# A change to a kernel

A Trainium2 kernel in raw Bass. Each change is traced through the code before it is run; then its result is given, and at the end why.

## The inputs

From the reference program:

~~~python
kernel_name = 'mk_perceiver_d2_seqx_r4_81c5ff'
~~~

The reference program's inputs, by name, type and shape:

~~~text
x: float32 [16, 64, 256]
ctx_1024: float32 [16, 1601, 256]
mask_BxS2_if0: int32 [16, 1601]
L0_xattn_Wk: float32 [256, 256]
L0_xattn_bk: float32 [256]
L0_xattn_Wv: float32 [256, 256]
L0_xattn_bv: float32 [256]
L0_xattn_Wq: float32 [256, 256]
L0_xattn_bq: float32 [256]
L0_xattn_Woff: float32 [80, 256]
L0_xattn_boff: float32 [80]
L0_xattn_Wo: float32 [256, 256]
L0_xattn_bo: float32 [256]
L0_attn_Wq: float32 [256, 256]
L0_attn_bq: float32 [256]
L0_attn_Wk: float32 [256, 256]
L0_attn_bk: float32 [256]
L0_attn_Wv: float32 [256, 256]
L0_attn_bv: float32 [256]
L0_attn_Wo: float32 [256, 256]
L0_attn_bo: float32 [256]
L0_attn_layerscale: float32 [256]
L0_ffn_router_scale: float32 [256]
L0_ffn_router_w: float32 [256, 8]
L0_ffn_gating_w: float32 [8, 2, 512, 256]
L0_ffn_linear_w: float32 [8, 512, 256]
L0_ffn_per_expert_scale: float32 [8]
L1_xattn_Wq: float32 [256, 1024]
L1_xattn_Wk: float32 [256, 1024]
L1_xattn_Wv: float32 [256, 1024]
L1_xattn_Wk_ip: float32 [256, 1024]
L1_xattn_Wv_ip: float32 [256, 1024]
L1_xattn_Wo: float32 [1024, 256]
L1_xattn_bo: float32 [256]
L1_attn_in_proj_w: float32 [512, 256]
L1_attn_conv_w: float32 [256, 4]
L1_attn_conv_b: float32 [256]
L1_attn_x_proj_w: float32 [33, 256]
L1_attn_A_log: float32 [256, 16]
L1_attn_D_param: float32 [256]
L1_attn_out_proj_w: float32 [256, 256]
L1_ffn_router_w: float32 [32, 256]
L1_ffn_router_bias: float32 [32]
L1_ffn_gate_w: float32 [32, 128, 256]
L1_ffn_up_w: float32 [32, 128, 256]
L1_ffn_down_w: float32 [32, 256, 128]
L1_ffn_sgate_w: float32 [512, 256]
L1_ffn_sup_w: float32 [512, 256]
L1_ffn_sdown_w: float32 [256, 512]
~~~

## The kernel

This version passes the check below. Parts that the changes do not touch are left out, as marked.

~~~python
import math
from contextlib import ExitStack
import concourse.bass as bass
from concourse import mybir
ALU = mybir.AluOpType
ACT = mybir.ActivationFunctionType
F32 = mybir.dt.float32
F32R = mybir.dt.float32r
I32 = mybir.dt.int32
AX = mybir.AxisListType.X
BANK = 512
P = 128
D = 256
C = D // P
NB, S = 16, 64
T = NB * S
NT = T // P
M = 1601
EPS = 1e-5
H0, HD0, NK = 16, 16, 5
PAIRS0 = H0 // 2
PK = PAIRS0 * NK
LOW, HIGH = 96, 1569
WN = LOW + M - HIGH
NWIN = 13
MPAD = NWIN * WN
# ... lines 27 to 37 left out
NS, KC = 16, 4
NPAR = 2 * NS + 1
E1, TOP1 = 32, 4
GROUPS = E1 // HC
SMALL = {}
# ... lines 43 to 45 left out
    ("boff", PK), ("bq", C), ("bk", C), ("rscale", C), ("pes", E0), ("rw0", C * E0),
    ("convw", C * KC), ("convb", C), ("alog", C * NS), ("dpar", C), ("rw1", C * E1), ("rb1", E1),
):
# ... lines 49 to 57 stand in the diff
    return ap.unsqueeze(dim).broadcast(dim, n)
def small(k, name):
    a, n = SMALL[name] if name in SMALL else EARLY[name]
    return (k.small if name in SMALL else k.early)[:, a:a + n]
# ... lines 62 to 68 left out
def norm_stage(nc, k, tag, clear=False, load=None):
    with ExitStack() as ctx:
        stats = ctx.enter_context(nc.sbuf_tensor(f"stats_{tag}", [P, NT, 6], F32))
        moments = ctx.enter_context(nc.sbuf_tensor(f"moments_{tag}", [P, NT, 2], F32))
        var_eps = ctx.enter_context(nc.sbuf_tensor(f"var_eps_{tag}", [P, NT], F32))
        rstd = ctx.enter_context(nc.sbuf_tensor(f"rstd_{tag}", [P, NT], F32))
        xn = ctx.enter_context(nc.sbuf_tensor(f"xn_{tag}", [P, NT, D], F32))
        turned = ctx.enter_context(nc.psum_tensor(f"turned_{tag}", [P, NT, BANK], F32))
        stats_done = ctx.enter_context(nc.semaphore(f"stats_done_{tag}"))
        moments_done = ctx.enter_context(nc.semaphore(f"moments_done_{tag}"))
        eps_added = ctx.enter_context(nc.semaphore(f"eps_added_{tag}"))
        rstd_done = ctx.enter_context(nc.semaphore(f"rstd_done_{tag}"))
        normed = ctx.enter_context(nc.semaphore(f"normed_{tag}"))
        tile_turned = ctx.enter_context(nc.semaphore(f"tile_turned_{tag}"))
        block = ctx.enter_context(nc.Block())
        if clear:
            @block.sync
            def _(sp):
                clear_semaphores(nc, sp)
        if load is not None:
            @block.sync
            def _(sp):
                load(sp)
# ... lines 92 to 105 left out
        def _(pool):
            pool.wait_ge(eps_added, 1)
            nc.gpsimd.tensor_tensor(rstd[:], var_eps[:], k.minus_half[:, 0:1].broadcast_to([P, NT]),
                                    ALU.pow).then_inc(rstd_done, 1)
        @block.tensor
        def _(pe):
            for t in range(NT):
                pe.wait_ge(normed, t + 1)
                for c in range(C):
                    last = nc.tensor.transpose(turned[:, t, c * P:(c + 1) * P], xn[:, t, c * P:(c + 1) * P], k.ident)
                last.then_inc(tile_turned, 1)
        @block.scalar
        def _(act):
            for t in range(NT):
                act.wait_ge(tile_turned, t + 1)
                nc.scalar.activation(k.h_t[:, :, t * P:(t + 1) * P],
                                     turned[:, t, 0:D].rearrange("p (c n) -> p c n", c=C), ACT.Copy)
def load_stage(nc, k, src):
    with ExitStack() as ctx:
# ... lines 125 to 136 left out
        block = ctx.enter_context(nc.Block())
        @block.sync
        def _(sp):
            sp.dma_start(mask_i[:], src["mask"]).then_inc(mask_in, 16)
            sp.dma_start(k.x[:], src["x"].rearrange("(t p) d -> p t d", p=P)).then_inc(rest_in, 16)
            sp.dma_start(k.small[:], src["small"]).then_inc(small_in, 16)
            sp.dma_start(k.rows[:], src["rows"]).then_inc(rest_in, 16)
            sp.dma_start(k.early[:], src["early"]).then_inc(rest_in, 16)
            sp.dma_start(k.bo1[:], src["bo1"]).then_inc(rest_in, 16)
            sp.wait_ge(rest_in, 64)
# ... lines 147 to 164 left out
        def _(pe):
            pe.wait_ge(len_step, 4)
            pe.wait_ge(consts_set, 1)
            nc.tensor.matmul(spread[:], k.ones[0:NB, :], diag[:], start=True, stop=True).then_inc(len_spread, 1)
def positions_stage(nc, k, src):
    with ExitStack() as ctx:
        def sb(name, shape, dt=F32):
            return ctx.enter_context(nc.sbuf_tensor(name, shape, dt))
        def sem(name):
            return ctx.enter_context(nc.semaphore(name))
# ... lines 175 to 188 left out
        side_done = sem("row_step")
        flag_summed = sem("flag_summed")
        block = ctx.enter_context(nc.Block())
# ... lines 192 to 197 stand in the diff
            for e in range(C):
                for g in range(2):
                    for c in range(C):
# ... lines 201 to 213 left out
            nc.tensor.matmul(flag_ps[:], far_any[:], k.ones[:, 0:1], start=True, stop=True).then_inc(flag_summed, 1)
        @block.scalar
        def _(act):
            for e in range(C):
                for g in range(2):
                    act.wait_ge(q_done, 2 * e + g + 1)
                    nc.scalar.activation(k.q0[:, e, g * 512:(g + 1) * 512], q_ps[:, e, g, :], ACT.Identity,
                                         bias=small(k, "bq")[:, e:e + 1]).then_inc(q_kept, 1)
        @block.vector
        def _(dve):
            def rep(ap):
                return ap.unsqueeze(1).broadcast_to([P, NB, PK])
# ... lines 226 to 273 left out
def near_attention(nc, k, src, ctx):
    def sb(name, shape, dt=F32):
        return ctx.enter_context(nc.sbuf_tensor(name, shape, dt))
    def ps(name, shape):
        return ctx.enter_context(nc.psum_tensor(name, shape, F32))
    def sem(name):
        return ctx.enter_context(nc.semaphore(name))
    wk, wv, w_in = k.wk0, k.wv0, k.wkv0_in
# ... lines 282 to 288 left out
    turned = sb("turned0", [P, 2, 512])
# ... lines 290 to 295 left out
    attn = sb("attn0", [P, PK])
    kept = sb("kept", [P, C, 2, S])
    kv_ps = ps("kv_ps", [P, 512])
    s_ps = ps("s_ps", [P, 2, 512])
    w_ps = ps("w_ps", [P, 2, 512])
    o_ps = ps("o_ps", [P, C, P])
    win_in = [sem(f"win_in{s}") for s in range(2)]
    kv_done, kv_kept, q_masked = sem("kv_done"), sem("kv_kept"), sem("q_masked")
    scored, dist_done, dist_abs, tent_done = sem("scored"), sem("dist_done"), sem("dist_abs"), sem("tent_done")
# ... lines 305 to 308 left out
    SOFT = 4
# ... lines 310 to 313 left out
    block = ctx.enter_context(nc.Block())
# ... lines 315 to 342 left out
            nc.tensor.matmul(kv_ps[:, C * WN:C * WN + D], k.ones[0:1, :], k.row("bv0"), start=False,
                             stop=True).then_inc(kv_done, 1)
# ... lines 345 to 502 left out
def far_attention(nc, k, src):
    with ExitStack() as ctx:
        def sb(name, shape, dt=F32):
            return ctx.enter_context(nc.sbuf_tensor(f"far_{name}", shape, dt))
        def ps(name, shape):
            return ctx.enter_context(nc.psum_tensor(f"far_{name}", shape, F32))
        def sem(name):
            return ctx.enter_context(nc.semaphore(f"far_{name}"))
        wk, wv, w_in = k.wk0, k.wv0, k.wkv0_in
# ... lines 512 to 516 left out
        turned = sb("turned", [P, 2, 512])
        part, score, shifted, weight, attn = (sb(n, [P, PK]) for n in ("part", "score", "shifted", "weight", "attn"))
        top, total, inv = (sb(n, [P, PAIRS0]) for n in ("top", "total", "inv"))
        kept, out_part, out_sum = sb("kept", [P, C, 2, S]), sb("out_part", [P, C, S]), sb("out_sum", [P, C, S])
        k_ps, v_ps, s_ps = ps("k_ps", [P, C, WN]), ps("v_ps", [P, D]), ps("s_ps", [P, 2, BANK])
        w_ps, o_ps = ps("w_ps", [P, 2, BANK]), ps("o_ps", [P, C, P])
        win_in, win2_in = sem("win_in"), sem("win2_in")
        k_done, k_kept, q_masked, scored = sem("k_done"), sem("k_kept"), sem("q_masked"), sem("scored")
# ... lines 525 to 527 left out
        attn_done, v_done, v_kept, dist2, dist2_abs, tent2_done = (
            sem(n) for n in ("attn_done", "v_done", "v_kept", "dist2", "dist2_abs", "tent2_done"))
        share_done, turned_done, turned_kept, out_done, masked, out_step, out_added, batch_out = (
            sem(n) for n in ("share_done", "turned_done", "turned_kept", "out_done", "masked", "out_step",
                             "out_added", "batch_out"))
        block = ctx.enter_context(nc.Block())
# ... lines 534 to 573 left out
                    nc.tensor.matmul(v_ps[:], k.ones[0:1, :], k.row("bv0"), start=False, stop=True).then_inc(v_done, 1)
# ... lines 575 to 639 left out
        def _(dve):
# ... lines 641 to 648 left out
            with dve.Fori(0, NB) as b:
                def scores(j, n):
# ... lines 651 to 662 left out
                def outputs(j, n):
# ... lines 664 to 669 left out
                    nc.vector.tensor_tensor(
                        kept[:], o_ps[:].rearrange("p c (r q) -> p c r q", r=2),
                        small(k, "mask2").unsqueeze(1).unsqueeze(3).broadcast_to([P, C, 2, S]),
                        ALU.mult).then_inc(masked, 1)
                    dve.wait_ge(masked, n + 2)
                    nc.vector.tensor_tensor(out_part[:], kept[:, :, 0, :], kept[:, :, 1, :],
                                            ALU.add).then_inc(out_step, 1)
                    dve.wait_ge(out_step, n + 1)
                    dve.wait_ge(out_added, n + (b + 1))
                    nc.vector.tensor_tensor(out_sum[:], out_sum[:], out_part[:], ALU.add).then_inc(out_added, 1)
                windows(dve, b, scores)
                at = b * 5
                dve.wait_ge(score_done, b * (NWIN + 1) + (NWIN + 1))
                nc.vector.tensor_reduce(top[:], paired(score), AX, ALU.max).then_inc(soft, 1)
                dve.wait_ge(soft, at + 1)
                nc.vector.tensor_tensor(paired(shifted), paired(score), by_pair(top), ALU.subtract).then_inc(shift, 1)
# ... lines 686 to 688 left out
                nc.vector.tensor_reduce(total[:], paired(weight), AX, ALU.add).then_inc(soft, 1)
                dve.wait_ge(soft, at + 2)
                nc.vector.reciprocal(inv[:], total[:]).then_inc(soft, 1)
                dve.wait_ge(soft, at + 3)
# ... lines 693 to 696 left out
                nc.vector.tensor_copy(k.ctx_t[:, :, bass.ds(b * S, S)], out_sum[:]).then_inc(soft, 1)
                dve.wait_ge(soft, at + 5)
                nc.vector.memset(out_sum[:], 0.0).then_inc(out_added, 1)
def local_attention(nc, k, src):
    far = nc.values_load(k.far_count[0:1, 0:1], min_val=0, max_val=1 << 23)
    with nc.If(far < 1):
        with ExitStack() as ctx:
# ... lines 704 to 733 stand in the diff
        block = ctx.enter_context(nc.Block())
        @block.sync
        def _(sp):
            sp.dma_start(out.rearrange("(t p) d -> p t d", p=P), k.x[:]).then_inc(stored, 16)
            sp.wait_ge(stored, 16)
def self_attention(nc, k, src):
# ... lines 740 to 881 stand in the diff
    with ExitStack() as ctx:
        def sb(name, shape, dt=F32):
            return ctx.enter_context(nc.sbuf_tensor(f"{name}_r{layer}", shape, dt))
        def sem(name):
            return ctx.enter_context(nc.semaphore(f"{name}_r{layer}"))
# ... lines 887 to 896 left out
        squared, w_scaled, logits_done = sem("squared"), sem("w_scaled"), sem("logits_done")
        rms_in, rms_done, step, shift_done, exp_done = (sem(x) for x in ("rms_in", "rms_done", "step", "shift", "exp"))
        padded, maxed, cut, marked_done = sem("padded"), sem("maxed"), sem("cut"), sem("marked")
        block = ctx.enter_context(nc.Block())
        @block.scalar
        def _(act):
            if layer == 0:
                nc.scalar.activation(square[:], k.h_t[:], ACT.Square).then_inc(squared, 1)
            experts_w.first_hi(act, k.h_t)
            act.wait_ge(shift_done, 1)
            nc.scalar.activation(weight[:], shifted[:], ACT.Exp).then_inc(exp_done, 1)
        @block.gpsimd
        def _(pool):
            experts_w.first_lo(pool)
            if layer == 0:
                pool.wait_ge(rms_in, 1)
                nc.gpsimd.tensor_tensor(rms[:], mean_sq[:], k.minus_half[:, 0:1].broadcast_to([P, NT]),
                                        ALU.pow).then_inc(rms_done, 1)
# ... lines 915 to 998 left out
        def sb(name, shape, dt=F32):
            return scope.enter_context(nc.sbuf_tensor(f"{name}_w{layer}", shape, dt))
        def sem(name):
            return scope.enter_context(nc.semaphore(f"{name}_w{layer}"))
# ... lines 1003 to 1008 left out
        self.h_t = [sb(f"h_{part}", [P, C, T], F32R) for part in ("hi", "lo")]
# ... lines 1010 to 1064 left out
        def sb(name, shape, dt=F32):
            return ctx.enter_context(nc.sbuf_tensor(f"{name}_e{layer}", shape, dt))
        def parts(name, shape):
            return [sb(f"{name}_hi", shape, F32R), sb(f"{name}_lo", shape, F32R)]
        def bank(name, n):
            return [ctx.enter_context(nc.psum_tensor(f"{name}{j}_e{layer}", [P, BANK], F32)) for j in range(n)]
        def sem(name):
            return ctx.enter_context(nc.semaphore(f"{name}_e{layer}"))
# ... lines 1073 to 1075 left out
        g_ps, u_ps, y_ps = bank("g_ps", 2), bank("u_ps", 2), bank("y_ps", 4)
        up_done, gate_done, y_done = sem("up_done"), sem("gate_done"), sem("y_done")
        gated = sem("gated")
        hidden_hi = sem("hidden_hi")
        hidden_split = sem("hidden_split")
        x_added = sem("x_added")
        first_added = sem("first_added")
        block = ctx.enter_context(nc.Block())
# ... lines 1084 to 1088 left out
        def _(sp):
            with sp.Fori(1, GROUPS_ALL) as g:
                sp.wait_ge(w.up_split, g * C)
                w.load(sp, g)
            if then is not None:
                then.load_first(sp)
# ... lines 1095 to 1228 left out
        self.i, self.each, self.split_each, self.at, self.splits = i, uses_per_tile // 2, splits_per_tile, at, splits
    def place(self, back=0):
        at = self.at - back
# ... lines 1232 to 1240 left out
    half = (M + 1) // 2
# ... lines 1242 to 1259 left out
        def sb(name, shape, dt=F32):
            return scope.enter_context(nc.sbuf_tensor(name, shape, dt))
        self.nc, self.src = nc, src
# ... lines 1263 to 1280 left out
def cross_attention(nc, k, src, first):
# ... lines 1282 to 1284 left out
    SCALE = HD1 ** -0.5
    TXT_EVEN = TXT + TXT % 2
    with ExitStack() as ctx:
        def sb(name, shape, dt=F32):
            return ctx.enter_context(nc.sbuf_tensor(name, shape, dt))
        def ps(name, shape):
            return ctx.enter_context(nc.psum_tensor(name, shape, F32))
        def sem(name):
            return ctx.enter_context(nc.semaphore(name))
        staged, wk, wq = first.staged, first.wk, first.wq
        wo = first.w_shared[:].rearrange("p (h d) -> p h d", h=PAIRS1)
# ... lines 1296 to 1303 left out
        bias = [sb(f"bias1{s}", [P, 2]) for s in range(2)]
# ... lines 1305 to 1307 left out
        ot = sb("ot1", [P, 4, P])
        head_out = sb("head_out", [P, PAIRS1, P])
        s_ps = ps("s1_ps", [P, 4, BANK])
        t_ps = [ps(f"t1_ps{j}", [P, BANK]) for j in range(2)]
        txt_ps, img_ps = ps("txt_ps", [P, BANK]), ps("img_ps", [P, BANK])
        wq_in, wk_in, wv_in, wo_in = first.wq_in, first.wk_in, sem("wv1_in"), sem("wo1_in")
        queried, projected = sem("queried"), sem("projected")
        piece_in, hi_done, ct_split, cn_split = first.piece_in, first.hi_done, first.ct_split, sem("cn_split")
        scored, topped, bias_done, exp_done = sem("scored1"), sem("topped1"), sem("bias1_done"), sem("exp1_done")
# ... lines 1317 to 1322 left out
        block = ctx.enter_context(nc.Block())
# ... lines 1324 to 1426 left out
            def turn(ring, g):
                bank = use(ring, True)
                for j in range(1 if g == 0 else 4):
                    blk = 0 if g == 0 else 4 * (g - 1) + j
                    first, width = (0, TXT) if g == 0 else (TXT + blk * IBLK, IBLK)
                    last = nc.tensor.transpose(t_ps[bank][0:width, j * P:(j + 1) * P],
                                               prob[:, first:first + width], k.ident)
                last.then_inc(t_done[bank], 1)
# ... lines 1435 to 1526 left out
        def keep(eng, copy, ring, out, rows=P, cols=BANK):
# ... lines 1528 to 1530 left out
        def keep_hi(act, ring, out, rows=P, cols=BANK):
# ... lines 1532 to 1534 left out
        def keep_lo(dve, ring, out, hi, rows=P, cols=BANK):
# ... lines 1536 to 1647 left out
def scan_layer(nc, k, src):
    HALF = T // 2
    HB = NB // 2
    with ExitStack() as outer:
        def keep(name, shape, dt=F32):
# ... lines 1653 to 1661 left out
        gated = keep("gated_y", [P, C, T])
        w_out_in = outer.enter_context(nc.semaphore("w_out_in"))
        with ExitStack() as ctx:
# ... lines 1665 to 1667 left out
            ps = ctx.enter_context(nc.psum_tensor("xz_ps", [P, 2 * C, 2, BANK], F32))
            proj_in = ctx.enter_context(nc.semaphore("proj_in"))
            projected = ctx.enter_context(nc.semaphore("projected"))
# ... lines 1671 to 1675 left out
            def _(sp):
                sp.dma_start(w_in_proj[:], src["win"]).then_inc(proj_in, 16)
                sp.dma_start(w_out[:], src["wout"]).then_inc(w_out_in, 16)
# ... lines 1679 to 1721 left out
        with ExitStack() as ctx:
# ... lines 1723 to 1733 left out
            exp_done = ctx.enter_context(nc.semaphore("exp_a_done"))
# ... lines 1735 to 1737 left out
            def _(sp):
                sp.dma_start(w_par[:], src["wpar"]).then_inc(par_in, 16)
# ... lines 1740 to 1784 left out
            def sb(name, shape):
                return ctx.enter_context(nc.sbuf_tensor(name, shape, F32))
            def sem(name):
                return ctx.enter_context(nc.semaphore(name))
# ... lines 1789 to 1901 left out
        with ExitStack() as ctx:
            o_ps = ctx.enter_context(nc.psum_tensor("scan_o_ps", [P, NT, BANK], F32))
            o_done = ctx.enter_context(nc.semaphore("scan_o_done"))
            block = ctx.enter_context(nc.Block())
            @block.tensor
            def _(pe):
                pe.wait_ge(w_out_in, 16)
                for t in range(NT):
                    for c in range(C):
                        last = nc.tensor.matmul(o_ps[:, t, 0:D], gated[:, c, t * P:(t + 1) * P], w_out[:, c, :],
                                                start=c == 0, stop=c == C - 1)
                    last.then_inc(o_done, 1)
            @block.vector
            def _(dve):
                for t in range(NT):
                    dve.wait_ge(o_done, t + 1)
                    nc.vector.tensor_tensor(k.x[:, t, :], k.x[:, t, :], o_ps[:, t, 0:D], ALU.add)
def perceiver_program(nc, src, out):
    with ExitStack() as ctx:
        k = Chip()
        def sb(name, shape, dt=F32, scope=ctx):
            return scope.enter_context(nc.sbuf_tensor(name, shape, dt))
        k.x = sb("x_sb", [P, NT, D])
        k.h_t = sb("h_t", [P, C, T])
        k.small = sb("small", [P, SMALL_N])
        k.ident = small(k, "ident")
        k.ones = sb("ones", [P, P])
        k.minus_half = sb("minus_half", [P, 1])
        k.log_s = sb("log_s", [P, 1])
        k.length = sb("length", [P, NB])
        k.far_count = sb("far_count", [1, 1], I32)
        k.combine = sb("combine", [P, NT, E1])
        k.bo1 = sb("bo1", [1, D])
        with ExitStack() as attentions:
# ... lines 1936 to 1941 stand in the diff
                k.pos = sb("pos", [P, NB + 1, PK], scope=local)
                k.ctx_t = sb("ctx_out_t", [P, C, T], scope=local)
                k.wq0, k.woff0 = sb("wq0", [P, C, D], scope=local), sb("woff0", [P, C, 2, PK], scope=local)
                k.wk0, k.wv0 = sb("wk0", [P, C, D], scope=local), sb("wv0", [P, C, D], scope=local)
                k.wq0_in, k.woff0_in, k.wkv0_in, k.iota_in = (
                    local.enter_context(nc.semaphore(n)) for n in ("wq0_in", "woff0_in", "wkv0_in", "iota_in"))
# ... lines 1948 to 1962 stand in the diff
                w = ExpertWeights(nc, ffn, 0, src["up0"], src["down0"])
                norm_stage(nc, k, "c", load=lambda sp: w.load(sp, 0))
# ... lines 1965 to 1975 left out
def _small_arrays(np, a):
    part = np.arange(P)
    near = np.concatenate([np.arange(LOW), np.arange(HIGH, M)])
    loc = (part % S)[:, None]
    ref = np.tile(np.arange(NK) + (-NK // 2), PAIRS0)
    def rep(v):
        return np.broadcast_to(np.asarray(v).reshape(1, -1), (P, np.asarray(v).size))
# ... lines 1983 to 1986 left out
    parts = dict(
        ident=np.eye(P), mask8=(part[:, None] // HD0 == np.arange(8)[None]) * 0.125,
        mask2=((part[:, None] % 32) // HD0 == np.arange(2)[None]), ref=rep(ref), loc=loc,
        boff=np.repeat(boff, S, axis=0), bq=cols(a["L0_xattn_bq"]), bk=cols(a["L0_xattn_bk"]),
        rscale=cols(a["L0_ffn_router_scale"]), pes=rep(a["L0_ffn_per_expert_scale"]),
        rw0=cols(a["L0_ffn_router_w"]), convw=cols(a["L1_attn_conv_w"]), convb=cols(a["L1_attn_conv_b"]),
# ... lines 1993 to 2001 stand in the diff
def _laid_out(np, a):
    def chunks(w):
        w = np.asarray(w)
        return w.reshape(w.shape[0] // P, P, -1).transpose(1, 0, 2)
    ctx = np.asarray(a["ctx_1024"])
    ctx_t = np.zeros((NB, P, C, MPAD), ctx.dtype)
# ... lines 2008 to 2018 left out
    sdown = np.asarray(a["L1_ffn_sdown_w"]).T.reshape(1, HC, P, D).transpose(0, 2, 1, 3)
    rows = np.arange(NWIN * WN)
    packed = _small_arrays(np, a)
# ... lines 2022 to 2035 stand in the diff
        wk1=np.stack([chunks(np.asarray(a[n]).T) for n in ("L1_xattn_Wk", "L1_xattn_Wk_ip")], axis=1),
        wv1=np.stack([chunks(a[n]) for n in ("L1_xattn_Wv", "L1_xattn_Wv_ip")], axis=1),
# ... lines 2038 to 2043 left out
def kernel(**inputs):
# ... lines 2045 to 2049 left out
    arrays = {f"in_{n}": v for n, v in laid.items()}
# ... lines 2051 to 2056 left out
~~~

## The check

Each version is built for the chip and then run in the instruction-level simulator with its race detector on. The run must end, and the outputs must be finite and agree with the reference within bounds. A version can fail by a data race, a semaphore race, a deadlock, NaN or inf, wrong values, a read of memory that it has not written, or a refusal by the build. The simulator fills memory that was never written with NaN and refuses most reads of bytes that still belong to an earlier tile.

## Change 1, to the kernel above

~~~diff
--- before.py
+++ after.py
@@ -49,9 +49,12 @@
     SMALL[_name] = (_at, _n)
     _at += _n
 SMALL_N = _at
-EARLY = {"same": (0, P), "iota": (P, WN), "ls": (P + WN, D)}
-EARLY_N = P + WN + D
-ROWS = {n: i for i, n in enumerate(("bv0", "bo0", "bqa", "bka", "bva", "boa"))}
+EARLY = {"iota": (0, WN)}
+EARLY_N = WN
+ROWS = {n: i for i, n in enumerate(("bv0",))}
+BIASES = {"same": (0, P), "bo0": (P, D), "ls": (P + D, D), "boa": (P + 2 * D, D), "bva": (P + 3 * D, D),
+          "bqka": (P + 4 * D, 2 * D)}
+BIASES_N = P + 6 * D
 class Chip:
     pass
 def broadcast(ap, dim, n):
@@ -192,6 +195,10 @@
         @block.sync
         def _(sp):
             sp.wait_ge(k.iota_in, 16)
+        @block.gpsimd
+        def _(pool):
+            pool.wait_ge(k.biases_in, 16)
+            nc.gpsimd.tensor_tensor(k.x[:], k.x[:], k.bias("bo0").unsqueeze(1).broadcast_to([P, NT, D]), ALU.add)
         @block.tensor
         def _(pe):
             pe.wait_ge(wq_in, 16)
@@ -704,30 +711,6 @@
             near_attention(nc, k, src, ctx)
     with nc.Else():
         far_attention(nc, k, src)
-def after_local(nc, k, src):
-    with ExitStack() as ctx:
-        wo = ctx.enter_context(nc.sbuf_tensor("wo0", [P, C, D], F32))
-        y_ps = ctx.enter_context(nc.psum_tensor("y0_ps", [P, NT, BANK], F32))
-        wo_in = ctx.enter_context(nc.semaphore("wo0_in"))
-        y_done = ctx.enter_context(nc.semaphore("y0_done"))
-        block = ctx.enter_context(nc.Block())
-        @block.sync
-        def _(sp):
-            sp.dma_start(wo[:], src["wo0"]).then_inc(wo_in, 16)
-        @block.tensor
-        def _(pe):
-            pe.wait_ge(wo_in, 16)
-            for t in range(NT):
-                for c in range(C):
-                    nc.tensor.matmul(y_ps[:, t, 0:D], k.ctx_t[:, c, t * P:(t + 1) * P], wo[:, c, :],
-                                     start=c == 0, stop=False)
-                nc.tensor.matmul(y_ps[:, t, 0:D], k.ones[0:1, :], k.row("bo0"), start=False,
-                                 stop=True).then_inc(y_done, 1)
-        @block.vector
-        def _(dve):
-            for t in range(NT):
-                dve.wait_ge(y_done, t + 1)
-                nc.vector.tensor_tensor(k.x[:, t, :], k.x[:, t, :], y_ps[:, t, 0:D], ALU.add)
 def store_stage(nc, k, out):
     with ExitStack() as ctx:
         stored = ctx.enter_context(nc.semaphore("stored"))
@@ -740,142 +723,238 @@
     with ExitStack() as ctx:
         def sb(name, shape, dt=F32):
             return ctx.enter_context(nc.sbuf_tensor(name, shape, dt))
+        def pair(name, shape):
+            return [sb(f"{name}{s}", shape) for s in range(2)]
         def bank(name):
-            return [ctx.enter_context(nc.psum_tensor(f"{name}{s}", [P, BANK], F32)) for s in range(2)]
+            return ctx.enter_context(nc.psum_tensor(name, [P, BANK], F32))
         def sem(name):
             return ctx.enter_context(nc.semaphore(name))
-        w = {n: sb(f"{n}a_w", [P, C, D]) for n in ("q", "k", "v", "o")}
-        h = [sb(f"ha{s}", [P, C, P]) for s in range(2)]
-        stats = [sb(f"stats_qk{s}", [P, 2, 6]) for s in range(2)]
-        moments = [sb(f"moments_qk{s}", [P, 2, 2]) for s in range(2)]
-        var_eps = [sb(f"var_eps_qk{s}", [P, 2]) for s in range(2)]
-        rstd = [sb(f"rstd_qk{s}", [P, 2]) for s in range(2)]
-        qkn = [sb(f"qkn{s}", [P, 2, D]) for s in range(2)]
-        qkt = [sb(f"qkt{s}", [P, 2, C, P]) for s in range(2)]
-        v = [sb(f"va{s}", [P, D]) for s in range(2)]
-        attn = [sb(f"attn_a{s}", [P, P]) for s in range(2)]
-        own = [sb(f"own{s}", [P, P]) for s in range(2)]
-        ot = [sb(f"ot_a{s}", [P, C, P]) for s in range(2)]
-        scaled = [sb(f"scaled{s}", [P, D]) for s in range(2)]
-        spare = sb("spare", [P, 1])
-        qk_ps, vy_ps, t_ps, s_ps = bank("qk_ps"), bank("vy_ps"), bank("t_ps"), bank("sa_ps")
-        w_in = sem("wa_in")
-        h_copied, qk_done, v_done = sem("h_copied"), sem("qk_done"), sem("va_done")
-        stat, aggr, eps_added, rstd_done, normed = (sem(f"{n}_qk") for n in ("stat", "aggr", "eps", "rstd", "normed"))
-        v_kept, qk_turned, qk_kept, scored = sem("va_kept"), sem("qk_turned"), sem("qk_kept"), sem("a_scored")
-        gated, masked, o_done, o_kept = sem("a_gated"), sem("a_masked"), sem("a_o_done"), sem("a_o_kept")
-        y_done, y_scaled, x_added = sem("a_y_done"), sem("a_y_scaled"), sem("a_x_added")
+        w = k.wa
+        stats, moments = sb("stats_b", [P, NT, 6]), sb("moments_b", [P, NT, 2])
+        var_eps, rstd = sb("var_eps_b", [P, NT]), sb("rstd_b", [P, NT])
+        xn = pair("xn_b", [P, D])
+        wo_scaled, bo_scaled = sb("wo_scaled", [P, C, D]), sb("bo_scaled", [P, D])
+        qk = pair("qk_a", [P, 2, D])
+        stats_qk, moments_qk = pair("stats_qk", [P, 2, 6]), pair("moments_qk", [P, 2, 2])
+        var_qk, rstd_qk = pair("var_qk", [P, 2]), pair("rstd_qk", [P, 2])
+        qkn = pair("qkn", [P, 2, D])
+        qkt = pair("qkt", [P, 2, C, P])
+        v = pair("va", [P, D])
+        attn, own = pair("attn_a", [P, P]), pair("own", [P, P])
+        ot = pair("ot_a", [P, C, P])
+        y0_ps, turn_ps, qk_ps, v_ps, qkt_ps, s_ps, o_ps, y_ps = (
+            bank(n) for n in ("y0_ps", "turn_ps", "qk_ps", "va_ps", "qkt_ps", "sa_ps", "oa_ps", "ya_ps"))
+        w_scaled, bo_added = sem("wo_scaled_done"), sem("bo_scaled_added")
+        y0_done, x0_added, stat, aggr, eps_added, rstd_done = (
+            sem(f"{n}_b") for n in ("y0_done", "x0_added", "stat", "aggr", "eps", "rstd_done"))
+        normed, turned, h_kept = sem("normed_b"), sem("turned_b"), sem("h_kept_b")
+        qk_done, v_done, qk_biased, v_kept = (sem(n) for n in ("qk_done", "va_done", "qk_biased", "va_kept"))
+        stat_qk, aggr_qk, eps_qk, rstd_qk_done, normed_qk = (
+            sem(f"{n}_qk") for n in ("stat", "aggr", "eps", "rstd_done", "normed"))
+        qk_turned, qk_kept, scored, gated, masked = (
+            sem(n) for n in ("qk_turned", "qk_kept", "a_scored", "a_gated", "a_masked"))
+        o_done, o_kept, y_done, x_added = (sem(n) for n in ("a_o_done", "a_o_kept", "a_y_done", "a_x_added"))
         block = ctx.enter_context(nc.Block())
-        @block.sync
-        def _(sp):
-            for n, a in (("q", src["wqa"]), ("k", src["wka"]), ("v", src["wva"]), ("o", src["woa"])):
-                sp.dma_start(w[n][:], a).then_inc(w_in, 16)
+        @block.tensor
+        def _(pe):
+            def first_output(t):
+                if t:
+                    pe.wait_ge(x0_added, t)
+                for c in range(C):
+                    last = nc.tensor.matmul(y0_ps[:, 0:D], k.ctx_t[:, c, t * P:(t + 1) * P], w["o0"][:, c, :],
+                                            start=c == 0, stop=c == C - 1)
+                last.then_inc(y0_done, 1)
+            def turn(t):
+                pe.wait_ge(normed, t + 1)
+                if t:
+                    pe.wait_ge(h_kept, t)
+                for c in range(C):
+                    last = nc.tensor.transpose(turn_ps[:, c * P:(c + 1) * P], xn[t % 2][:, c * P:(c + 1) * P], k.ident)
+                last.then_inc(turned, 1)
+            def queries_keys(t):
+                pe.wait_ge(h_kept, t + 1)
+                if t:
+                    pe.wait_ge(qk_biased, t)
+                for c in range(C):
+                    last = nc.tensor.matmul(qk_ps[:], k.h_t[:, c, t * P:(t + 1) * P], w["qk"][:, c, :],
+                                            start=c == 0, stop=c == C - 1)
+                last.then_inc(qk_done, 1)
+            def values(t):
+                if t:
+                    pe.wait_ge(v_kept, t)
+                for c in range(C):
+                    last = nc.tensor.matmul(v_ps[:, 0:D], k.h_t[:, c, t * P:(t + 1) * P], w["v"][:, c, :],
+                                            start=c == 0, stop=c == C - 1)
+                last.then_inc(v_done, 1)
+            def turn_queries_keys(t):
+                pe.wait_ge(normed_qk, t + 1)
+                if t:
+                    pe.wait_ge(qk_kept, t)
+                for j in range(2):
+                    for c in range(C):
+                        last = nc.tensor.transpose(qkt_ps[:, (j * C + c) * P:(j * C + c + 1) * P],
+                                                   qkn[t % 2][:, j, c * P:(c + 1) * P], k.ident)
+                last.then_inc(qk_turned, 1)
+            def scores(t):
+                pe.wait_ge(qk_kept, t + 1)
+                if t:
+                    pe.wait_ge(gated, t)
+                for c in range(C):
+                    last = nc.tensor.matmul(s_ps[:, 0:P], qkt[t % 2][:, 1, c, :], qkt[t % 2][:, 0, c, :],
+                                            start=c == 0, stop=c == C - 1)
+                last.then_inc(scored, 1)
+            def outputs(t):
+                pe.wait_ge(masked, t + 1)
+                pe.wait_ge(v_kept, t + 1)
+                if t:
+                    pe.wait_ge(o_kept, t)
+                for c in range(C):
+                    last = nc.tensor.matmul(o_ps[:, c * P:(c + 1) * P], v[t % 2][:, c * P:(c + 1) * P], own[t % 2][:],
+                                            start=True, stop=True)
+                last.then_inc(o_done, 1)
+            def projected(t):
+                pe.wait_ge(o_kept, t + 1)
+                if t:
+                    pe.wait_ge(x_added, t)
+                for c in range(C):
+                    last = nc.tensor.matmul(y_ps[:, 0:D], ot[t % 2][:, c, :], wo_scaled[:, c, :],
+                                            start=c == 0, stop=c == C - 1)
+                last.then_inc(y_done, 1)
+            pe.wait_ge(k.wo0_in, 16)
+            first_output(0)
+            first_output(1)
+            pe.wait_ge(k.wa_in, 16 * 3)
+            pe.wait_ge(w_scaled, 1)
+            for t in range(NT + 1):
+                if t < NT:
+                    turn(t)
+                if t:
+                    turn_queries_keys(t - 1)
+                if t < NT:
+                    queries_keys(t)
+                if t:
+                    scores(t - 1)
+                if t < NT:
+                    values(t)
+                if t:
+                    outputs(t - 1)
+                if t + 2 < NT:
+                    first_output(t + 2)
+                if t:
+                    projected(t - 1)
+        @block.scalar
+        def _(act):
+            for t in range(NT + 1):
+                if t < NT:
+                    act.wait_ge(turned, t + 1)
+                    nc.scalar.activation(k.h_t[:, :, t * P:(t + 1) * P],
+                                         turn_ps[:, 0:D].rearrange("p (c n) -> p c n", c=C),
+                                         ACT.Copy).then_inc(h_kept, 1)
+                if t:
+                    s, u = (t - 1) % 2, t - 1
+                    act.wait_ge(qk_turned, u + 1)
+                    nc.scalar.activation(qkt[s][:].rearrange("p j c n -> p (j c n)"), qkt_ps[:],
+                                         ACT.Copy).then_inc(qk_kept, 1)
+                    act.wait_ge(scored, u + 1)
+                    nc.scalar.activation(attn[s][:], s_ps[:, 0:P], ACT.Sigmoid, bias=k.log_s[:, 0:1],
+                                         scale=1.0 / math.sqrt(D)).then_inc(gated, 1)
+                    act.wait_ge(o_done, u + 1)
+                    nc.scalar.activation(ot[s][:].rearrange("p c n -> p (c n)"), o_ps[:, 0:D],
+                                         ACT.Copy).then_inc(o_kept, 1)
         @block.gpsimd
         def _(pool):
-            with pool.Fori(0, NT // 2) as i:
-                for s in range(2):
-                    pool.wait_ge(x_added, i * 2 + 2)
-                    nc.gpsimd.tensor_copy(h[s][:], k.h_t[:, :, bass.ds(i * 2 * P + s * P, P)]).then_inc(h_copied, 1)
-                for s in range(2):
-                    pool.wait_ge(eps_added, i * 2 + (s + 1))
-                    nc.gpsimd.tensor_tensor(rstd[s][:], var_eps[s][:], k.minus_half[:, 0:1].broadcast_to([P, 2]),
-                                            ALU.pow).then_inc(rstd_done, 1)
-        @block.tensor
-        def _(pe):
-            pe.wait_ge(w_in, 64)
-            with pe.Fori(0, NT // 2) as i:
-                for s in range(2):
-                    pe.wait_ge(h_copied, i * 2 + (s + 1))
-                    for j, n in enumerate("qk"):
-                        for c in range(C):
-                            nc.tensor.matmul(qk_ps[s][:, j * D:(j + 1) * D], h[s][:, c, :], w[n][:, c, :],
-                                             start=c == 0, stop=False)
-                        last = nc.tensor.matmul(qk_ps[s][:, j * D:(j + 1) * D], k.ones[0:1, :], k.row(f"b{n}a"),
-                                                start=False, stop=True)
-                    last.then_inc(qk_done, 1)
-                    for c in range(C):
-                        nc.tensor.matmul(vy_ps[s][:, 0:D], h[s][:, c, :], w["v"][:, c, :], start=c == 0, stop=False)
-                    nc.tensor.matmul(vy_ps[s][:, 0:D], k.ones[0:1, :], k.row("bva"), start=False,
-                                     stop=True).then_inc(v_done, 1)
-                for s in range(2):
-                    pe.wait_ge(normed, i * 2 + (s + 1))
-                    for j in range(2):
-                        for c in range(C):
-                            last = nc.tensor.transpose(t_ps[s][:, (j * C + c) * P:(j * C + c + 1) * P],
-                                                       qkn[s][:, j, c * P:(c + 1) * P], k.ident)
-                    last.then_inc(qk_turned, 1)
-                for s in range(2):
-                    pe.wait_ge(qk_kept, i * 2 + (s + 1))
-                    for c in range(C):
-                        last = nc.tensor.matmul(s_ps[s][:, 0:P], qkt[s][:, 1, c, :], qkt[s][:, 0, c, :],
-                                                start=c == 0, stop=c == C - 1)
-                    last.then_inc(scored, 1)
-                for s in range(2):
-                    pe.wait_ge(masked, i * 2 + (s + 1))
-                    pe.wait_ge(v_kept, i * 2 + (s + 1))
-                    for c in range(C):
-                        last = nc.tensor.matmul(t_ps[s][:, c * P:(c + 1) * P], v[s][:, c * P:(c + 1) * P], own[s][:],
-                                                start=True, stop=True)
-                    last.then_inc(o_done, 1)
-                for s in range(2):
-                    pe.wait_ge(o_kept, i * 2 + (s + 1))
-                    for c in range(C):
-                        nc.tensor.matmul(vy_ps[s][:, 0:D], ot[s][:, c, :], w["o"][:, c, :], start=c == 0, stop=False)
-                    nc.tensor.matmul(vy_ps[s][:, 0:D], k.ones[0:1, :], k.row("boa"), start=False,
-                                     stop=True).then_inc(y_done, 1)
-        @block.scalar
-        def _(act):
-            with act.Fori(0, NT // 2) as i:
-                for s in range(2):
-                    act.wait_ge(v_done, i * 2 + (s + 1))
-                    nc.scalar.activation(v[s][:], vy_ps[s][:, 0:D], ACT.Copy).then_inc(v_kept, 1)
-                for s in range(2):
-                    act.wait_ge(qk_turned, i * 2 + (s + 1))
-                    nc.scalar.activation(qkt[s][:].rearrange("p j c n -> p (j c n)"), t_ps[s][:],
-                                         ACT.Copy).then_inc(qk_kept, 1)
-                for s in range(2):
-                    act.wait_ge(scored, i * 2 + (s + 1))
-                    nc.scalar.activation(attn[s][:], s_ps[s][:, 0:P], ACT.Sigmoid, bias=k.log_s[:, 0:1],
-                                         scale=1.0 / math.sqrt(D)).then_inc(gated, 1)
-                for s in range(2):
-                    act.wait_ge(o_done, i * 2 + (s + 1))
-                    nc.scalar.activation(ot[s][:].rearrange("p c n -> p (c n)"), t_ps[s][:, 0:D],
-                                         ACT.Copy).then_inc(o_kept, 1)
+            ls = k.bias("ls")
+            def root_of_norm(t):
+                pool.wait_ge(eps_added, t + 1)
+                nc.gpsimd.tensor_tensor(rstd[:, t:t + 1], var_eps[:, t:t + 1], k.minus_half[:, 0:1],
+                                        ALU.pow).then_inc(rstd_done, 1)
+            def root_of_queries_keys(t):
+                pool.wait_ge(eps_qk, t + 1)
+                nc.gpsimd.tensor_tensor(rstd_qk[t % 2][:], var_qk[t % 2][:], k.minus_half[:, 0:1].broadcast_to([P, 2]),
+                                        ALU.pow).then_inc(rstd_qk_done, 1)
+            pool.wait_ge(k.wa_in, 16 * 3)
+            nc.gpsimd.tensor_tensor(wo_scaled[:], w["o"][:], ls.unsqueeze(1).broadcast_to([P, C, D]),
+                                    ALU.mult).then_inc(w_scaled, 1)
+            root_of_norm(0)
+            nc.gpsimd.tensor_tensor(bo_scaled[:], k.bias("boa"), ls, ALU.mult).then_inc(w_scaled, 1)
+            root_of_norm(1)
+            pool.wait_ge(w_scaled, 2)
+            for t in range(NT):
+                pool.wait_ge(normed, t + 1)
+                nc.gpsimd.tensor_tensor(k.x[:, t, :], k.x[:, t, :], bo_scaled[:], ALU.add).then_inc(bo_added, 1)
+                root_of_queries_keys(t)
+                if t + 2 < NT:
+                    root_of_norm(t + 2)
         @block.vector
         def _(dve):
-            dve.sem_inc(x_added, 2)
-            with dve.Fori(0, NT // 2) as i:
-                for s in range(2):
-                    dve.wait_ge(qk_done, i * 2 + (s + 1))
-                    for j in range(2):
-                        nc.vector.bn_stats(stats[s][:, j, :], qk_ps[s][:, j * D:(j + 1) * D]).then_inc(stat, 1)
-                dve.wait_ge(stat, i * 4 + 4)
-                nc.vector.memset(spare[:], 0.0)
-                for s in range(2):
-                    for j in range(2):
-                        nc.vector.bn_aggr(moments[s][:, j, :], stats[s][:, j, :]).then_inc(aggr, 1)
-                for s in range(2):
-                    dve.wait_ge(aggr, i * 4 + (2 * s + 2))
-                    nc.vector.tensor_scalar(var_eps[s][:], moments[s][:, :, 1], EPS, None,
-                                            ALU.add).then_inc(eps_added, 1)
-                for s in range(2):
-                    dve.wait_ge(rstd_done, i * 2 + (s + 1))
-                    for j in range(2):
-                        last = nc.vector.tensor_scalar(qkn[s][:, j, :], qk_ps[s][:, j * D:(j + 1) * D],
-                                                       moments[s][:, j, 0:1], rstd[s][:, j:j + 1],
-                                                       ALU.subtract, ALU.mult)
-                    last.then_inc(normed, 1)
-                for s in range(2):
-                    dve.wait_ge(gated, i * 2 + (s + 1))
-                    nc.vector.tensor_tensor(own[s][:], attn[s][:], small(k, "same"), ALU.mult).then_inc(masked, 1)
-                for s in range(2):
-                    dve.wait_ge(y_done, i * 2 + (s + 1))
-                    nc.vector.tensor_tensor(scaled[s][:], vy_ps[s][:, 0:D], small(k, "ls"),
-                                            ALU.mult).then_inc(y_scaled, 1)
-                for s in range(2):
-                    dve.wait_ge(y_scaled, i * 2 + (s + 1))
-                    xt = k.x[:, bass.ds(i * 2 + s, 1), :].rearrange("p a d -> p (a d)")
-                    nc.vector.tensor_tensor(xt, xt, scaled[s][:], ALU.add).then_inc(x_added, 1)
+            def add_first_output(t):
+                dve.wait_ge(y0_done, t + 1)
+                nc.vector.tensor_tensor(k.x[:, t, :], k.x[:, t, :], y0_ps[:, 0:D], ALU.add).then_inc(x0_added, 1)
+                dve.wait_ge(x0_added, t + 1)
+                nc.vector.bn_stats(stats[:, t, :], k.x[:, t, :]).then_inc(stat, 1)
+                dve.wait_ge(stat, t + 1)
+                nc.vector.bn_aggr(moments[:, t, :], stats[:, t, :]).then_inc(aggr, 1)
+                dve.wait_ge(aggr, t + 1)
+                nc.vector.tensor_scalar(var_eps[:, t:t + 1], moments[:, t, 1:2], EPS, None,
+                                        ALU.add).then_inc(eps_added, 1)
+            def norm(t):
+                dve.wait_ge(rstd_done, t + 1)
+                if t >= 2:
+                    dve.wait_ge(turned, t - 1)
+                nc.vector.tensor_scalar(xn[t % 2][:], k.x[:, t, :], moments[:, t, 0:1], rstd[:, t:t + 1],
+                                        ALU.subtract, ALU.mult).then_inc(normed, 1)
+            def bias_queries_keys(t):
+                dve.wait_ge(qk_done, t + 1)
+                nc.vector.tensor_tensor(qk[t % 2][:].rearrange("p j d -> p (j d)"), qk_ps[:], k.bias("bqka"),
+                                        ALU.add).then_inc(qk_biased, 1)
+            def measure_queries_keys(t):
+                s = t % 2
+                dve.wait_ge(qk_biased, t + 1)
+                for j in range(2):
+                    nc.vector.bn_stats(stats_qk[s][:, j, :], qk[s][:, j, :]).then_inc(stat_qk, 1)
+                for j in range(2):
+                    dve.wait_ge(stat_qk, 2 * t + j + 1)
+                    nc.vector.bn_aggr(moments_qk[s][:, j, :], stats_qk[s][:, j, :]).then_inc(aggr_qk, 1)
+                dve.wait_ge(aggr_qk, 2 * t + 2)
+                nc.vector.tensor_scalar(var_qk[s][:], moments_qk[s][:, :, 1], EPS, None, ALU.add).then_inc(eps_qk, 1)
+            def norm_queries_keys(t):
+                s = t % 2
+                dve.wait_ge(rstd_qk_done, t + 1)
+                if t >= 2:
+                    dve.wait_ge(qk_turned, t - 1)
+                for j in range(2):
+                    last = nc.vector.tensor_scalar(qkn[s][:, j, :], qk[s][:, j, :], moments_qk[s][:, j, 0:1],
+                                                   rstd_qk[s][:, j:j + 1], ALU.subtract, ALU.mult)
+                last.then_inc(normed_qk, 1)
+            def mask_other_batch(t):
+                dve.wait_ge(gated, t + 1)
+                nc.vector.tensor_tensor(own[t % 2][:], attn[t % 2][:], k.bias("same"), ALU.mult).then_inc(masked, 1)
+            def bias_values(t):
+                dve.wait_ge(v_done, t + 1)
+                nc.vector.tensor_tensor(v[t % 2][:], v_ps[:, 0:D], k.bias("bva"), ALU.add).then_inc(v_kept, 1)
+            def add_projected(t):
+                dve.wait_ge(y_done, t + 1)
+                dve.wait_ge(bo_added, t + 1)
+                nc.vector.tensor_tensor(k.x[:, t, :], k.x[:, t, :], y_ps[:, 0:D], ALU.add).then_inc(x_added, 1)
+            add_first_output(0)
+            add_first_output(1)
+            norm(0)
+            for t in range(NT + 1):
+                if t:
+                    norm_queries_keys(t - 1)
+                if t < NT:
+                    bias_queries_keys(t)
+                if t:
+                    mask_other_batch(t - 1)
+                if t < NT:
+                    measure_queries_keys(t)
+                    bias_values(t)
+                if t + 2 < NT:
+                    add_first_output(t + 2)
+                if t + 1 < NT:
+                    norm(t + 1)
+                if t:
+                    add_projected(t - 1)
 def route(nc, k, layer, experts_w):
     n, top_n = (E0, 2) if layer == 0 else (E1, TOP1)
     PAD, MARK = -1e30, 1e30
@@ -1936,6 +2015,12 @@
             rows = k.rows = sb("rows", [1, len(ROWS), D], scope=attentions)
             k.early = sb("early", [P, EARLY_N], scope=attentions)
             k.row = lambda name: rows[:, ROWS[name], :]
+            biases = sb("biases", [P, BIASES_N], scope=attentions)
+            k.bias = lambda name: biases[:, BIASES[name][0]:BIASES[name][0] + BIASES[name][1]]
+            k.wa = {n: sb(f"{n}_w", [P, C, m], scope=attentions)
+                    for n, m in (("o0", D), ("qk", 2 * D), ("v", D), ("o", D))}
+            k.biases_in, k.wo0_in, k.wa_in = (
+                attentions.enter_context(nc.semaphore(n)) for n in ("biases_in", "wo0_in", "wa_in"))
             with ExitStack() as local:
                 k.iota_all = sb("iota_all", [P, NWIN * WN], scope=local)
                 k.q0 = sb("q0", [P, C, T], scope=local)
@@ -1948,15 +2033,16 @@
                 def load_local(sp):
                     for buffer, name, loaded in ((k.wq0, "wq0", k.wq0_in), (k.woff0, "woff0", k.woff0_in),
                                                  (k.wk0, "wk0", k.wkv0_in), (k.wv0, "wv0", k.wkv0_in),
-                                                 (k.iota_all, "iota_all", k.iota_in)):
+                                                 (k.iota_all, "iota_all", k.iota_in), (biases, "biases", k.biases_in),
+                                                 (k.wa["o0"], "wo0", k.wo0_in), (k.wa["qk"], "wqka", k.wa_in),
+                                                 (k.wa["v"], "wva", k.wa_in), (k.wa["o"], "woa", k.wa_in),
+                                                 ):
                         sp.dma_start(buffer[:], src[name]).then_inc(loaded, 16)
                 load_stage(nc, k, src)
                 norm_stage(nc, k, "a", load=load_local)
                 positions_stage(nc, k, src)
                 local_attention(nc, k, src)
-                after_local(nc, k, src)
-            norm_stage(nc, k, "b")
-            self_attention(nc, k, src)
+                self_attention(nc, k, src)
         with ExitStack() as cross:
             first = CrossFirst(nc, cross, src)
             with ExitStack() as ffn:
@@ -1993,9 +2079,12 @@
         alog=cols(a["L1_attn_A_log"]), dpar=cols(a["L1_attn_D_param"]),
         rw1=cols(np.asarray(a["L1_ffn_router_w"]).T), rb1=rep(a["L1_ffn_router_bias"]),
     )
-    early = dict(same=(part[:, None] // S == part[None] // S), iota=rep(near), ls=rep(a["L0_attn_layerscale"]))
+    early = dict(iota=rep(near))
+    biases = dict(same=(part[:, None] // S == part[None] // S), bo0=rep(a["L0_xattn_bo"]), ls=rep(a["L0_attn_layerscale"]),
+                  boa=rep(a["L0_attn_bo"]), bva=rep(a["L0_attn_bv"]),
+                  bqka=np.concatenate([rep(a["L0_attn_bq"]), rep(a["L0_attn_bk"])], axis=1))
     packed = []
-    for arrays, places in ((parts, SMALL), (early, EARLY)):
+    for arrays, places in ((parts, SMALL), (early, EARLY), (biases, BIASES)):
         assert list(arrays) == list(places) and all(v.shape == (P, places[n][1]) for n, v in arrays.items())
         packed.append(np.concatenate([np.asarray(v, dtype=np.float32) for v in arrays.values()], axis=1))
     return packed
@@ -2022,14 +2111,13 @@
     laid = dict(
         iota_all=np.broadcast_to(np.where(rows < M, rows, 1 << 20).astype(np.float32), (P, NWIN * WN)),
         x=np.asarray(a["x"]).reshape(T, D), mask=a["mask_BxS2_if0"], small=packed[0], early=packed[1],
-        rows=np.stack([np.asarray(a[n]) for n in ("L0_xattn_bv", "L0_xattn_bo", "L0_attn_bq", "L0_attn_bk",
-                                                  "L0_attn_bv", "L0_attn_bo")])[None],
+        biases=packed[2], rows=np.asarray(a["L0_xattn_bv"])[None, None],
         bo1=np.asarray(a["L1_xattn_bo"])[None],
         ctx_t=ctx_t, ctx_n=ctx_n.transpose(0, 2, 1, 3),
         wq0=chunks(np.asarray(a["L0_xattn_Wq"]).T), wk0=chunks(np.asarray(a["L0_xattn_Wk"]).T),
         wv0=chunks(np.asarray(a["L0_xattn_Wv"]).T), wo0=chunks(np.asarray(a["L0_xattn_Wo"]).T),
         woff0=chunks(woff.T).reshape(P, C, 2, PK),
-        wqa=chunks(np.asarray(a["L0_attn_Wq"]).T), wka=chunks(np.asarray(a["L0_attn_Wk"]).T),
+        wqka=np.concatenate([chunks(np.asarray(a[n]).T) for n in ("L0_attn_Wq", "L0_attn_Wk")], axis=2),
         wva=chunks(np.asarray(a["L0_attn_Wv"]).T), woa=chunks(np.asarray(a["L0_attn_Wo"]).T),
         up0=up0.transpose(0, 3, 2, 1), down0=np.asarray(a["L0_ffn_linear_w"]).reshape(E0, HC, P, D).transpose(0, 2, 1, 3),
         wq1=chunks(a["L1_xattn_Wq"]),
~~~

### Trace

1. The diff in order:
- Tables: `EARLY` shrinks to `iota`, `ROWS` to `bv0`; new `BIASES`, 128 + 6·256 = 1664 columns.
- `positions_stage`: a Pool block adds `bo0` to `k.x` after `biases_in`.
- `after_local` is removed, with `wo0_in`, `y0_done` and the row matmul.
- `self_attention` is rewritten: eight one-bank PSUM tensors, pairs in SBUF, 29 new semaphores, x update and norm "b" folded in.
- `perceiver_program`: `biases`, `k.wa`, three semaphores in `attentions`; `load_local` gains five DMAs; `norm_stage "b"` goes.
- Host arrays: `biases`, `wqka`, one-row `rows`.

2. Who writes the new names? `load_local` loads `biases` (inc `biases_in` 16), `wo0` (`wo0_in` 16), then `wqka`, `wva`, `woa` (`wa_in` 48). The dictionary keys are `o0`, `qk`, `v`, `o`, and each gets its DMA. The `wqka` array concatenates two [P, C, 256] on axis 2 into [P, C, 512], matching `("qk", 2 * D)`. `rows` is [1, 1, 256], matching `len(ROWS)` = 1. The `biases` dict order (same, bo0, ls, boa, bva, bqka) equals that of `BIASES`, with widths 128, 256, 256, 256, 256, 512, so the assertion holds.

3. Are the DMA waits full? `k.wa_in, 16 * 3` is the total of all three DMAs; the Trainium skill's DMA page says only the full count means everything landed. `biases_in` is waited by Pool in `positions_stage`. DVE reads `bqka`, `same` and `bva` with no wait of its own, but every such use follows `norm(0)`, which waits `rstd_done` from Pool, and Pool passed `biases_in` earlier on its queue. Closed.

4. `positions_stage` writes `k.x` from Pool. Norm "a" read x in an earlier block, and the next printed reader is the add in `self_attention`, in a later block. The printed positions lines use `k.q0`, `q_ps` and flags; the remainder is left out. No conflict appears in the printed lines.

5. PSUM space: y0, turn, qk, va, qkt, sa, oa, ya are [P, 512] fp32, one bank each, 8 of 8. The old version also held 4·2 = 8. The width-512 matmul into `qk_ps` fills exactly one bank.

6. Bank reuse, t = 0, 1, 7. `y0_ps`: `first_output(t)` waits `x0_added >= t`, raised by the DVE add that read tile t−1. `turn_ps`: waits `h_kept >= t`. `qk_ps`: `qk_biased >= t`. `v_ps`: `v_kept >= t`. `qkt_ps`: `qk_kept >= t`. `s_ps`: `gated >= t`. `o_ps`: `o_kept >= t`. `y_ps`: `x_added >= t`. Each semaphore is incremented by the reader of that bank, so PE never overlaps it.

7. SBUF pairs, tile t over t−2. `xn`: `norm` waits `turned >= t-1`, so turn(t−2) is done. `qkn`: `qk_turned >= t-1`. Does `v[t%2]` lack a guard? `bias_values(t)` waits only `v_done >= t+1`. PE issues `outputs(t-2)` in trip t−1 and `values(t)` in trip t, and matmuls complete in program order per the Trainium skill's TensorE page, so it is ordered.

8. The same test on the others. `own[t%2]`: mask(t) needs gated t+1, hence scores(t), issued in trip t+1 after outputs(t−2) in trip t−1. `attn`: scores(u) follows outputs(u−2), which waited `masked >= u-1`. `qkt`: turn_queries_keys(u) follows scores(u−2). `ot`: outputs(u) in trip u+1 follows projected(u−2) in trip u−1. `qk[t%2]`: queries_keys(t) follows turn_queries_keys(t−2), which waited `normed_qk`, and DVE waits `qk_done`. `rstd_qk`: Pool's write at t needs eps_qk t+1, behind that same chain. `var_qk`: DVE waited `rstd_qk_done` in norm(t−2). None is left open.

9. `k.x` has two writers. Tile t: DVE adds y0 and waits `x0_added` before `bn_stats`; `norm(t)` reads it and raises `normed`; Pool waits `normed >= t+1`, adds `bo_scaled`, raises `bo_added`; `add_projected` waits `bo_added >= t+1`. Every pair is ordered.

10. Semaphore `w_scaled` has two increments, and PE waits for 1 meaning the first. Could the second (`bo_scaled`) satisfy it first? Both are Pool instructions; each Q7 core takes them in order, and an instruction completes once all eight cores finish, so the second cannot complete first. Pool itself waits for 2 before reading `bo_scaled` at t = 0. The remaining counters each rise from one engine.

11. Deadlock, head. PE first_output(0); DVE adds, x0_added 1; PE first_output(1); DVE reaches eps 2; Pool scales weights and does root(0), root(1); DVE norm(0) gives normed 1. PE trip 0: turn, queries_keys, values, then first_output(2) with x0_added already 2. DVE trip 0: bias, measure, values, add_first_output(2), norm(1) with rstd_done 2 already given. Pool trip 0: add x0, root_queries_keys(0), root_norm(2) on eps_added 3, which DVE reaches before needing rstd_done 3.

12. Deadlock, trip 1. DVE norm_queries_keys(0) has rstd_qk_done 1; PE turn(1), turn_queries_keys(0), queries_keys(1) with qk_biased 1; DVE bias(1); ACT copies h(1), then qkt(0); PE scores(0); ACT sigmoid; DVE mask(0), measure(1); PE values(1), outputs(0), first_output(3) with x0_added 3; DVE add_first_output(3), norm(2) with rstd_done 3; PE projected(0) after o_kept 1; DVE add_projected(0). Trip 8 holds only the t−1 halves on PE, ACT and DVE; Pool ends at trip 7 having given bo_added 8 and rstd_qk_done 8. No cycle.

13. Same-engine DVE reads after writes: `stat`, `aggr`, `qk_biased`, `stat_qk` and `aggr_qk` are each waited before use. The removed `spare` memset carried no wait. Pool touches only SBUF; each DVE add has one PSUM input.

14. Values: (o·Wo + bo)·ls = o·(Wo·ls) + bo·ls, with ls along the output columns of `w["o"]`. Adding bo0 early to x precedes norm b, as before. The v and qk biases are replicated over partitions, matching the former ones-row matmuls.

15. SBUF: `biases` 6656 B plus `k.wa` 10240 B, less 1536 for `early` and 5120 for `rows`: net 10240 B more during the local attentions. Near-attention sizes are left out, so the total cannot be formed.

16. Weighing: the riskiest new access is the overwrite of `v[t % 2]`, closed by PE order between `outputs(t-2)` and `values(t)`. No printed line supplies a fault; residual doubt is space and the unseen positions lines. The forecast is that the version passes.

Verdict before the run: it passes the check (chance of passing: 82 in 100).

### Result

The version passed the check. It also gave the right result on a Trainium2 chip.

## Why change 1 passed

A near version failed with a data race:

~~~text
PsumBankConflict: PSUM bank conflict (core 0): DVE READ(y0_ps) and the earlier PE WRITE(y0_ps) both use PSUM bank 0, partitions 0-31, and nothing orders them: the earlier instruction is PE instruction #1102 and engine DVE is only synchronized with PE instructions through #1100.
Prior Instruction I-2058 :  PE Matmult out=[dt.float32@y0_ps_set+256:[[512, 128], [1, 256]]] in=[dt.float32@o0_w_set+256:[[512, 128], [1, 256]], dt.float32@ctx_out_t_set+1152:[[2048, 128], [1, 128]]] start_tensor_calc=False stop_tensor_calc=True tile_size=(128, 128) tile_position=(0, 0)  update:S[y0_done_b]++1
[cut]
~~~

From that version to this one (the hunks that bear on the fault; 7 others are left out):

~~~diff
--- before.py
+++ after.py
@@ -757,43 +756,38 @@
         o_done, o_kept, y_done, x_added = (sem(n) for n in ("a_o_done", "a_o_kept", "a_y_done", "a_x_added"))
         block = ctx.enter_context(nc.Block())
-        def half(t):
-            return slice((t % 2) * D, (t % 2 + 1) * D)
-        def quarter(t):
-            return slice((t % 2) * P, (t % 2 + 1) * P)
         @block.tensor
         def _(pe):
             def first_output(t):
-                if t >= 2:
-                    pe.wait_ge(x0_added, t - 1)
+                if t:
+                    pe.wait_ge(x0_added, t)
                 for c in range(C):
-                    last = nc.tensor.matmul(y0_ps[:, half(t)], k.ctx_t[:, c, t * P:(t + 1) * P], w["o0"][:, c, :],
+                    last = nc.tensor.matmul(y0_ps[:, 0:D], k.ctx_t[:, c, t * P:(t + 1) * P], w["o0"][:, c, :],
                                             start=c == 0, stop=c == C - 1)
                 last.then_inc(y0_done, 1)
             def turn(t):
                 pe.wait_ge(normed, t + 1)
-                if t >= 2:
-                    pe.wait_ge(h_kept, t - 1)
+                if t:
+                    pe.wait_ge(h_kept, t)
                 for c in range(C):
-                    at = (t % 2) * D + c * P
-                    last = nc.tensor.transpose(turn_ps[:, at:at + P], xn[t % 2][:, c * P:(c + 1) * P], k.ident)
+                    last = nc.tensor.transpose(turn_ps[:, c * P:(c + 1) * P], xn[t % 2][:, c * P:(c + 1) * P], k.ident)
                 last.then_inc(turned, 1)
             def queries_keys(t):
                 pe.wait_ge(h_kept, t + 1)
-                if t >= 2:
-                    pe.wait_ge(qk_biased, t - 1)
+                if t:
+                    pe.wait_ge(qk_biased, t)
                 for c in range(C):
-                    last = nc.tensor.matmul(qk_ps[t % 2][:], k.h_t[:, c, t * P:(t + 1) * P], w["qk"][:, c, :],
+                    last = nc.tensor.matmul(qk_ps[:], k.h_t[:, c, t * P:(t + 1) * P], w["qk"][:, c, :],
                                             start=c == 0, stop=c == C - 1)
                 last.then_inc(qk_done, 1)
             def values(t):
-                if t >= 2:
-                    pe.wait_ge(v_kept, t - 1)
+                if t:
+                    pe.wait_ge(v_kept, t)
                 for c in range(C):
-                    last = nc.tensor.matmul(v_ps[:, half(t)], k.h_t[:, c, t * P:(t + 1) * P], w["v"][:, c, :],
+                    last = nc.tensor.matmul(v_ps[:, 0:D], k.h_t[:, c, t * P:(t + 1) * P], w["v"][:, c, :],
                                             start=c == 0, stop=c == C - 1)
                 last.then_inc(v_done, 1)
             def turn_queries_keys(t):
                 pe.wait_ge(normed_qk, t + 1)
-                if t >= 1:
+                if t:
                     pe.wait_ge(qk_kept, t)
                 for j in range(2):
@@ -896,5 +890,5 @@
             def add_first_output(t):
                 dve.wait_ge(y0_done, t + 1)
-                nc.vector.tensor_tensor(k.x[:, t, :], k.x[:, t, :], y0_ps[:, half(t)], ALU.add).then_inc(x0_added, 1)
+                nc.vector.tensor_tensor(k.x[:, t, :], k.x[:, t, :], y0_ps[:, 0:D], ALU.add).then_inc(x0_added, 1)
                 dve.wait_ge(x0_added, t + 1)
                 nc.vector.bn_stats(stats[:, t, :], k.x[:, t, :]).then_inc(stat, 1)
~~~

The place most open to a break is a PSUM bank that PE fills for one tile while DVE or ACT still drains the tile before. For `y0_ps` the line that keeps it right is `if t: pe.wait_ge(x0_added, t)`. `x0_added` is raised by the DVE add that read the bank, so `first_output(1)` cannot write until tile 0 has been read, and DVE waits `y0_done` at t + 1 before reading.

The near version put tiles in alternate halves with `half(t)` and waited only `if t >= 2`, for `t - 1`. `first_output(1)` then had no wait on DVE's read of tile 0. The message shows this: the PE write is at `y0_ps_set+256`, reading `ctx_out_t_set+1152`, which is 1024 + 128, so c = 1 and t = 1. DVE is synchronized only through #1100, while the write is #1102. DVE's `y0_done` of 1 covers tile 0 alone. The columns are disjoint, yet both use bank 0, partitions 0-31.

The deciding rule is in the message and on the Trainium skill's PSUM page alike: engines must be ordered per bank and quadrant, and a different address in it still collides. No run of the near version past this stop, or on a chip, is shown.

The trace in hindsight. The forecast was right. Step 6 decided it: it pairs each of the eight banks with a semaphore raised by that bank's reader, `x0_added >= t` for `y0_ps` among them. Step 8 misnames one wait: for `var_qk` the DVE wait on `rstd_qk_done` stands in `norm_queries_keys(t-2)`, while `norm` waits `rstd_done`. Recounted: 29 semaphores, 8 banks, 1664 bias columns, 6656 + 10240 - 1536 - 5120 = 10240 B. Steps 4 and 15 rested on left-out lines, the positions stage and the near-attention sizes; the pass settles the check's side of both, and the chip run gave the right result. The trace named no fault.

To carry over. When a change splits a PSUM bank into column halves or merges tiles into one bank, check that each PE write waits for the other engine's last read of that whole bank and quadrant, not just of the same columns.
